# A change to a kernel

A Trainium2 kernel in raw Bass. Each change is traced through the code before it is run; then its result is given, and at the end why.

## The inputs

From the reference program:

~~~python
kernel_name = 'mk_cond_resid_d2_seqx_r2_a05498'
_drawn_inputs = setup_inputs
def setup_inputs(seed: int=0):
    np.random.seed(seed)
    _w = jnp.asarray
    def _rec_inputs():
        import jax
        import jax.numpy as jnp
        _rk = jax.random.key(seed)
        x = -0.000125 + 0.9999 * jax.random.normal(jax.random.fold_in(_rk, 1), (32, 128, 512), jnp.float32)
        _lenS = 128 - jax.random.randint(jax.random.fold_in(_rk, 7), (32,), 0, max(1, 128 // 4) + 1, jnp.int32)
        _lenS2 = 128 - jax.random.randint(jax.random.fold_in(_rk, 8), (32,), 0, max(1, 128 // 4) + 1, jnp.int32)
        cond_1024 = -0.00493535 + 1.00056 * jax.random.normal(jax.random.fold_in(_rk, 11), (32, 512), jnp.float32)
        return (x, cond_1024)
    x, cond_1024 = _rec_inputs()
    def _L0_cond_setup():
        import jax, jax.numpy as jnp
        import numpy as np
        N, T, D, H = (64, 256, 512, 512)
        key = jax.random.key(seed)
        k1, k2, k3, k4 = jax.random.split(key, 4)
        x = jax.random.normal(k1, (N, T, D), dtype=jnp.float32)
        h0 = jax.random.normal(k2, (N, H), dtype=jnp.float32)
        Wx = jax.random.normal(k3, (D, H), dtype=jnp.float32) / np.sqrt(D)
        Wh = jax.random.normal(k4, (H, H), dtype=jnp.float32) / np.sqrt(H)
        b = jnp.zeros((H,), dtype=jnp.float32)
        return {'x': x, 'h0': h0, 'Wx': Wx, 'Wh': Wh, 'b': b}
    _L0_cond_all = _L0_cond_setup()
    _L0_cond_in = {k: v for k, v in _L0_cond_all.items() if k in ('Wx', 'Wh', 'b')}
    del _L0_cond_all
    def _L1_cond_setup():
        import jax, jax.numpy as jnp
        import numpy as np
        import math
        N, T, D, H = (64, 256, 512, 512)
        key = jax.random.key(seed)
        k1, k2, k3, k4 = jax.random.split(key, 4)
        x = jax.random.normal(k1, (N, T, D), dtype=jnp.float32)
        h0 = jax.random.normal(k2, (N, H), dtype=jnp.float32)
        Wx = jax.random.normal(k3, (D, 4 * H), dtype=jnp.float32) / math.sqrt(D)
        Wh = jax.random.normal(k4, (H, 4 * H), dtype=jnp.float32) / math.sqrt(H)
        b = jnp.zeros((4 * H,), dtype=jnp.float32)
        return {'x': x, 'h0': h0, 'Wx': Wx, 'Wh': Wh, 'b': b}
    _L1_cond_all = _L1_cond_setup()
    _L1_cond_in = {k: v for k, v in _L1_cond_all.items() if k in ('Wx', 'Wh', 'b')}
    del _L1_cond_all
    return {'x': x, 'cond_1024': cond_1024, 'L0_cond_Wx': _L0_cond_in['Wx'], 'L0_cond_Wh': _L0_cond_in['Wh'], 'L0_cond_b': _L0_cond_in['b'], 'L1_cond_Wx': _L1_cond_in['Wx'], 'L1_cond_Wh': _L1_cond_in['Wh'], 'L1_cond_b': _L1_cond_in['b']}
def setup_inputs(seed=0):
    import zlib
    import numpy as np
    out = dict(_drawn_inputs(seed))
    spreads = {'L0_cond_b': (0.0, 0.1), 'L1_cond_b': (0.0, 0.295)}
    factors = {}
    for name, (base, spread) in spreads.items():
        noise = np.random.default_rng([zlib.crc32(name.encode()), seed]).standard_normal(out[name].shape)
        drawn = base * np.exp(spread * noise) if base else spread * noise
        out[name] = jnp.asarray(drawn.astype(out[name].dtype))
    for name, factor in factors.items():
        out[name] = (out[name] * factor).astype(out[name].dtype)
    return out
~~~

## The kernel

This version passes the check below. Parts that the changes do not touch are left out, as marked.

~~~python
from contextlib import ExitStack
import concourse.bass as bass
from concourse import mybir
ALU = mybir.AluOpType
ACT = mybir.ActivationFunctionType
F32 = mybir.dt.float32
F16 = mybir.dt.float16
BF16 = mybir.dt.bfloat16
I32 = mybir.dt.int32
P = 128
TG = 4
DMA = 16
LAG = 7
NX = 8
N0 = 2
S1 = 6
G1 = S1 // TG
# ... lines 18 to 23 stand in the diff
def rnn_lstm_kernel(nc, x, h0, WxR, WhR, bR, WxL, WhL, bL, out):
    B, T, D = x.shape
    H = WhR.shape[0]
    J = H // P
    G = WhL.shape[1] // H
    GH = G * H
    GU = G * P
    NG = T // TG
    assert D == H and B * J == P and TG * B == P and J == TG and GU == 512 and B == 32
    ctx = ExitStack()
    with ctx:
# ... lines 35 to 43 left out
        wxl = [[sb(f"wxl_hi{k}", [P, GH], F16) for k in range(J)], [sb(f"wxl_lo{k}", [P, GH], F16) for k in range(J)]]
        wr_raw = [sb("whr_raw", [P, J * H]), sb("wxr_raw", [P, J * H])]
        wr = [[sb(f"whr_{part}", [P, J * H], F16) for part in ("hi", "lo")], [sb(f"wxr_{part}", [P, J * H], F16) for part in ("hi", "lo")]]
        bias_l = sb("bias_l", [P, GU])
        bias_r_0 = sb("bias_r_and_zeros", [P, 2 * P])
        bias_r = bias_r_0[:, 0:P]
        xb = [sb(f"xb{i}", [P, TG, P]) for i in range(NX)]
        xT = [sb(f"xT{i}", [P, J, TG, B]) for i in range(2)]
# ... lines 52 to 62 left out
        gates = sb("gates", [P, GU])
# ... lines 64 to 90 left out
        g_inverses = sb("g_inverses", [P, 6, NG])
# ... lines 92 to 96 left out
        g_scale, g_scale_r = g_inverses[:, 1:3, :], g_inverses[:, 4:6, :]
        OF_H, OF_X = 0, 1
# ... lines 99 to 107 left out
        yA = [wr_raw[OF_H][:, i * 8 * P:(i + 1) * 8 * P].rearrange("p (a k q b) -> p a k q b", a=8, k=2, q=2) for i in range(2)]
        yS = [[wxl_raw[0][:, (2 * part + i) * 448:(2 * part + i + 1) * 448].bitcast(F16) for i in range(2)] for part in (0, 1)]
        peak_row, peak_largest, peak_wide = wxl_raw[2][0:1, 0:4 * P], wxl_raw[2][0:1, 4 * P:4 * P + 4], wxl_raw[3][:, 0:4]
        HALF = 2 * P
# ... lines 112 to 170 left out
        y_split = sem("y_split")
# ... lines 172 to 176 left out
        y_blocks = sem("y_blocks")
# ... lines 178 to 188 left out
        lstm_mm = sem("lstm_product")
        lstm_if_mm = sem("lstm_product_of_i_and_f")
        lstm_pre = sem("lstm_preactivation")
        l_seeded = sem("lstm_bias_in_place")
        lstm_act = sem("lstm_activation")
        lstm_fc = sem("lstm_products_of_c")
        lstm_c = sem("lstm_c")
        lstm_h = sem("lstm_h")
# ... lines 197 to 202 left out
        stored = sem("out_stored")
        stored_by_act = sem("out_stored_by_scalar")
        END = T + LAG
# ... lines 206 to 211 left out
        BATCHES = [(G1, 3)] + [(g, 4) for g in range(4, NG, 4)]
        BY_PRODUCT = 3
        BATCH_AT = [SCALE_AT[OF_X], 12] + [TG * g - 6 for g, _ in BATCHES[2:BY_PRODUCT]] + [TG * g - 7 for g, _ in BATCHES[BY_PRODUCT:]]
# ... lines 215 to 217 left out
        TURN_X_AT.update({4 * g - 4: g for g in range(3, NG)})
        PEAK_AT = {4 * g - 19: [g] for g in range(8, NG)}
# ... lines 220 to 222 left out
        PEAK_ON_ACT_AT = {3: [1], 7: [2], 8: [3], 9: [4], 10: [5, 6, 7]}
        W_BOUND_AT = {1: [(OF_H, 0)], 2: [(OF_H, 1)], 3: [(OF_H, 2)], 4: [(OF_H, 3)], 6: [(OF_X, 0)], 7: [(OF_X, 1), (OF_X, 2)], 8: [(OF_X, 3)]}
        W_HIGH_AT = {5: [(OF_H, 0)], 6: [(OF_H, 1), (OF_H, 2)], 7: [(OF_H, 3)], 9: [(OF_X, 1), (OF_X, 2)], 10: [(OF_X, 3)]}
        W_HIGH_LATE_AT = {8: [(OF_X, 0)]}
# ... lines 227 to 233 stand in the diff
        Y_HALVES_AT.update({4 * g + 4: g for g in range(G1 + 1, G2)})
        T_ORDER = (1, 3, 2, 4)
        T_MADE_AT = {14 + i: range(3 * i, min(32, 3 * i + 3)) for i in range(11)}
        T_HIGH_AT = {k: [(T_ORDER[i // 2], i % 2)] for i, k in enumerate((17, 18, 19, 21, 22, 23, 24, 25))}
        T_LOW_AT = T_HIGH_AT
        TURN_FIRST = range(R0, S2 + LAG - 1)
# ... lines 240 to 244 left out
            return EXCHANGE[OF_X] + i
        def group_scales(eng, g):
            eng.wait_ge(scale_step, X_STEPS * (batch_of(g) + 1))
        def y_turned(g):
# ... lines 249 to 255 stand in the diff
        def gates_psum(s, half):
            if s < S3:
                return ps_l[s % 4][:, half * HALF:(half + 1) * HALF]
            return ps_l[(s - S2) // 2 % 2 * 2 + half][:, s % 2 * HALF:(s % 2 + 1) * HALF]
        def y_splits(s):
            return s // TG - G1 + 1 if s < S2 else G2 - G1 + (s - S2) // 2 + 1
# ... lines 262 to 265 left out
            dst, src = [v[:, rows:2 * rows].rearrange("p (k m n) -> p k m n", k=J // 2, m=2) for v in (halves, whole)]
            return [(halves[:, 0:rows], whole[:, 0:rows])] + [(dst[:, :, 1 - m, :], src[:, :, m, :]) for m in (0, 1)]
        def first_in_halves(g):
            return max(0, S1 - TG * g)
        def in_halves(v, g):
# ... lines 271 to 280 stand in the diff
        raw = [whl_raw, wxl_raw]
        split = [whl, wxl]
        def wait(eng, s, value):
            if value > 0:
                eng.wait_ge(s, value)
# ... lines 286 to 292 stand in the diff
        def unscale_l(s):
            g, _ = group(s)
            return 1.0 if s < N0 else m_unscale[:, :] if s < S1 else unscale[:, g:g + 1]
        def sliced_dram(t, first):
            v = t.rearrange("b t (j u) -> j b t u", j=J)
            return [v[j, :, first:first + TG, :] for j in range(J)]
# ... lines 299 to 302 left out
        def quarter(j):
            return slice(j * B, (j + 1) * B)
        def input_product_done(eng, s):
            if s == 0:
                eng.wait_ge(lstm_mm, 1)
            elif s > 0:
# ... lines 309 to 317 stand in the diff
                eng.dma_start(xb[g % NX][quarter(j), :, :], src).then_inc(x_in[g % NX], DMA)
        @block.sync
        def _(sp):
            def load_chunk(dst, w, k, loaded, behind):
                sp.wait_ge(behind, DMA)
                sp.dma_start(dst, chunk_rows(w, k)).then_inc(loaded, DMA)
            load_x(sp, 0)
            sp.dma_start(wr_raw[OF_X][:, :], WxR.rearrange("(p k) n -> p (k n)", k=J)).then_inc(s_wr[OF_X], DMA)
            sp.dma_start(wr_raw[OF_H][:, :], WhR.rearrange("(p k) n -> p (k n)", k=J)).then_inc(s_wr[OF_H], DMA)
            load_chunk(whl_raw[0][:, :], WhL, 0, s_whl[0], s_wr[OF_X])
            load_chunk(whl_raw[1][:, :], WhL, 1, s_whl[1], s_wr[OF_H])
            load_x(sp, 1)
# ... lines 330 to 335 left out
            load_x(sp, 2)
            sp.wait_ge(s_wxl[2], DMA)
            load_x(sp, 3)
            for g in range(4, NX):
                load_x(sp, g)
            def peaks_to_row(i):
                first, count = BATCHES[i]
                sp.wait_ge(x_peaked, first + count - G1)
                if i == BY_PRODUCT:
                    sp.wait_ge(t_split, 8)
                wait(sp, row_reduced, i - BY_PRODUCT)
                sp.dma_start(peak_row,
                             peaks[:, X_PEAK + first:X_PEAK + first + count]).then_inc(row_loaded, DMA)
            def peaks_to_all(i):
                n = i - BY_PRODUCT
                sp.wait_ge(row_reduced, n + 1)
                wait(sp, scale_step, X_STEPS * (i - 1) + 1 if n > 0 else 0)
                sp.dma_start(peak_wide, peak_largest.unsqueeze(1).broadcast_to([1, P, 4])).then_inc(wide_loaded, DMA)
            for g in range(NG - 1):
# ... lines 355 to 357 left out
                sp.wait_ge(out_done, TG * (g + 1))
                for j, dst in enumerate(sliced_dram(out, g * TG)):
                    sp.dma_start(dst, xb[g % NX][quarter(j), :, :]).then_inc(stored, DMA)
                if g + NX < NG:
                    sp.wait_ge(stored, DMA * J * (g + 1))
                    load_x(sp, g + NX)
            sp.wait_ge(out_done, T - 1)
# ... lines 365 to 374 stand in the diff
            pool.wait_ge(ident_zero, 1)
            nc.gpsimd.affine_select(out=ident[:, :], in_=ident[:, :], compare_op=ALU.not_equal, fill=1.0, base=0,
                                    pattern=[[-1, P]], channel_multiplier=1).then_inc(ident_done, 1)
            nc.gpsimd.memset(ones[:, :], 1.0).then_inc(ones_done, 1)
            nc.gpsimd.memset(bias_r_0[:, P:2 * P], 0.0).then_inc(bias_r_zeros, 1)
            def add_out(s):
                g, t = group(s)
                pool.wait_ge(lstm_h, s + 1)
                if N0 <= s + 1 < T:
                    pool.wait_ge(lstm_lo, s + 2 - N0)
                nc.gpsimd.tensor_tensor(xb[g % NX][:, t, :], xb[g % NX][:, t, :], h_l[s % 2][:, :], ALU.add).then_inc(out_done, 1)
            def add_y(r):
                g, t = group(r)
# ... lines 388 to 392 left out
                nc.gpsimd.tensor_tensor(xb[g % NX][:, t, :], xb[g % NX][:, t, :], h_r[r % 2][:, :], ALU.add).then_inc(y_done, 1)
# ... lines 394 to 396 left out
            def t_piece(i):
                n, chunk, cols = T_ORDER[i // 8], i % 8 // 4, i % 4 * HALF
# ... lines 399 to 409 left out
                nc.gpsimd.tensor_tensor(dst, a, b, ALU.subtract).then_inc(t_made, 1)
            def constants():
                pool.wait_ge(t_split, 4)
                nc.gpsimd.memset(zeros, 0.0).then_inc(const_done, 1)
                nc.gpsimd.tensor_tensor(bias_diff, bias_l[:, 0:HALF], bias_l[:, HALF:GU], ALU.subtract).then_inc(const_done, 1)
            def y_block(s, out, a, b, op):
                y = yA[s // TG % 2][:, :, :, s % TG // 2, :]
                nc.gpsimd.tensor_tensor(y[:, out, :, :], y[:, a, :, :], y[:, b, :, :], op).then_inc(y_blocks, 1)
            def y_in_blocks(s):
                done = 4 * ((s - S2) // 2)
# ... lines 420 to 422 left out
                pool.wait_ge(y_blocks, done + 1)
                y_block(s, 5, 4, 2, ALU.subtract)
                pool.wait_ge(y_blocks, done + 3)
# ... lines 426 to 432 left out
            def add_yT(r):
                g, t = group(r)
                if g >= G2:
                    if t == 0:
# ... lines 437 to 440 left out
                        else:
                            pool.wait_ge(y_split, y_splits(4 * (g - 1) - 1))
                    first = 0 if t % 2 else 2
                    pool.wait_ge(rnn_hT, r + 2)
                    nc.gpsimd.tensor_tensor(yA[g % 2][:, first:first + 2, :, t // 2, :],
# ... lines 446 to 448 left out
                if t == 0:
                    pool.wait_ge(x_turned, g + 1)
                    if g == 2:
                        pool.wait_ge(lstm_mm, N0)
                        pool.wait_ge(w_split[OF_H], 1)
                    if g == 3:
                        input_product_done(pool, TG - 1)
                    if g == 4:
                        input_product_done(pool, S1 - 1)
                        pool.wait_ge(y_split, 1)
                    if g >= 5:
                        pool.wait_ge(y_split, g - 1 - G1)
                pool.wait_ge(rnn_hT, r + 2)
                nc.gpsimd.tensor_tensor(y_turned(g)[:, :, t, :], xT[g % 2][:, :, t, :], hT_r[:, :, :], ALU.add).then_inc(yT_done, 1)
            for k in range(END):
                if 0 <= k - LAG < T - 1:
                    add_out(k - LAG)
                if R0 <= k < RS:
                    add_bias_r16(k)
                for i in T_MADE_AT.get(k, []):
                    t_piece(i)
                if k == CONST_AT:
# ... lines 471 to 477 stand in the diff
                    add_y(k)
        @block.scalar
        def _(act):
            act.dma_start(h0n[:, :], h0.rearrange("b (j u) -> j b u", j=J)).then_inc(s_h0, DMA)
            act.dma_start(bias_rows_r, bR.rearrange("(j u) -> j u", j=J)).then_inc(s_bias_r, DMA)
            act.dma_start(bias_rows_l.rearrange("j (g u) -> j g u", g=G),
                          bL.rearrange("(g j u) -> j g u", g=G, j=J)).then_inc(s_bias_l, DMA)
            act.wait_ge(ones_done, 1)
            nc.scalar.activation(table_first[:, :], ones[:, 0:1], ACT.Sigmoid)
            act.wait_ge(bias_mm, 1)
            nc.scalar.activation(bias_r, ps_l[2][:, 0:P], ACT.Copy).then_inc(bias_done, 1)
            def bias_of_l():
                act.wait_ge(bias_mm, 2)
                nc.scalar.activation(bias_l[:, :], ps_l[1][:, :], ACT.Copy).then_inc(bias_done, 1)
            def seed_step_0():
                act.wait_ge(bias_done, 2)
                act.wait_ge(banks_written, 1)
                nc.scalar.activation(ps_l[0][:, :], bias_l[:, :], ACT.Copy).then_inc(l0_seeded, 1)
            def x16_hi(g):
                act.wait_ge(x_turned, g + 1)
                group_scales(act, g)
                if g - 2 >= RG:
                    act.wait_ge(x_mm, TG * (g - 1))
                nc.scalar.activation(x16[0][g % 2][:, :, :], xT[g % 2][:, :, :, :].rearrange("p k t b -> p k (t b)"), ACT.Copy,
                                     scale=g_scale_r[:, OF_X, g:g + 1]).then_inc(x16_high, 1)
            def y_scale(g):
                first, end = N0 if g == 0 else 0, min(TG, S1 - TG * g)
                act.wait_ge(yT_done, TG * g + end)
                act.wait_ge(m_step, 2)
                y = y_turned(g)[:, :, first:end, :]
                nc.scalar.activation(y, y, ACT.Copy, scale=m_scale[:, :]).then_inc(y_scaled, 1)
            def y_hi(g):
                act.wait_ge(yT_done, TG * (g + 1))
                group_scales(act, g)
                if g == G1:
                    act.wait_ge(lstm_mm, N0)
                    act.wait_ge(w_split[OF_H], J)
                if g - 2 >= G1:
                    input_product_done(act, TG * (g - 1) - 1)
                nc.scalar.activation(in_halves(y16[0][g % 2], g), in_f32(g), ACT.Copy,
                                     scale=g_scale[:, OF_X, g:g + 1]).then_inc(y_high, 1)
# ... lines 519 to 529 stand in the diff
                act.wait_ge(y_split, y_splits(TG * 2))
                if n == 4:
                    act.wait_ge(r_split, 6)
                    act.wait_ge(x_mm, R0)
                nc.scalar.activation(tw[n][0][:, chunk, :], t_block(n, chunk), ACT.Copy,
                                     scale=w_scale[:, OF_X:OF_X + 1]).then_inc(t_high, 1)
            def zero_first(p):
                s = pair_step(p)
                act.wait_ge(const_done, 2)
                sums_taken(act, s - 3)
                nc.scalar.activation(gates_psum(s, 0), zeros, ACT.Copy).then_inc(a_zeroed, 1)
            def bias_second(p):
                s = pair_step(p)
                sums_taken(act, s - 3)
                g, _ = group(s)
                nc.scalar.activation(gates_psum(s + 1, 1), bias_l[:, HALF:GU], ACT.Copy,
                                     scale=g_inverses[:, 0, g:g + 1]).then_inc(b_biased, 1)
            def copy_m1(p):
                s = pair_step(p)
                act.wait_ge(m1_mm, p + 1)
                nc.scalar.activation(gates_psum(s, 1), gates_psum(s, 0), ACT.Copy).then_inc(m1_copied, 1)
            def copy_m7(p):
                s = pair_step(p)
                act.wait_ge(m5_mm, p + 1)
                nc.scalar.activation(gates_psum(s + 1, 0), gates_psum(s + 1, 1), ACT.Copy).then_inc(m7_copied, 1)
            def take_u2(p):
                s = pair_step(p)
                g, _ = group(s)
                act.wait_ge(m6_mm, p + 1)
                wait(act, in_21_done, p)
                nc.scalar.activation(u2, gates_psum(s, 1), ACT.Copy, scale=unscale[:, g:g + 1]).then_inc(u2_out, 1)
            def take_u4(p):
                s = pair_step(p)
                g, _ = group(s)
                act.wait_ge(m5_mm, p + 1)
                sums_taken(act, s - 3)
                nc.scalar.activation(in_22[p % 2], gates_psum(s, 1), ACT.Copy, scale=unscale[:, g:g + 1]).then_inc(u4_out, 1)
            def weight_bound(of, k):
                act.wait_ge((s_whl, s_wxl)[of][k], DMA)
                nc.scalar.activation(split[of][1][k][:, :].bitcast(BF16), raw[of][k][:, :], ACT.Abs,
                                     accum_out=peaks[:, J * of + k:J * of + k + 1]).then_inc(w_peaked[of], 1)
            def peak_by_act(g):
# ... lines 572 to 574 left out
                else:
                    act.wait_ge(w_split[OF_H], J)
                    act.wait_ge(lstm_mm, N0)
# ... lines 578 to 580 left out
            def rnn_weight_bound():
                act.wait_ge(s_wr[OF_H], DMA)
                nc.scalar.activation(wr[OF_H][1][:, :].bitcast(BF16), wr_raw[OF_H][:, :], ACT.Abs,
                                     accum_out=peaks[:, R_PEAK + OF_H:R_PEAK + OF_H + 1]).then_inc(r_peaked, 1)
            def weight_high(of, k):
                act.wait_ge(w_step[of], W_STEPS)
                nc.scalar.activation(split[of][0][k][:, :], raw[of][k][:, :], ACT.Copy,
                                     scale=w_scale[:, of:of + 1]).then_inc(w_high[of], 1)
            def rnn_weight_high(of):
                act.wait_ge(r_step, R_STEPS)
                for dst, src in r_parts(wr[of][0], wr_raw[of]):
                    nc.scalar.activation(dst, src, ACT.Copy, scale=r_scale[:, of:of + 1]).then_inc(r_high[of], 1)
            def other_half_out(r):
# ... lines 594 to 597 left out
                nc.scalar.activation(xr[r % 2][64:128, :], ps_r[r % 2][0:64, P:2 * P], ACT.Copy,
                                     scale=unscale_r[0:64, g:g + 1]).then_inc(r16_out, 1)
            def seed_f32(r):
# ... lines 601 to 603 left out
                nc.scalar.activation(ps_r[r % 2][:, 0:P], bias_r, ACT.Copy).then_inc(r_seeded, 1)
            def seed_r(r):
# ... lines 606 to 610 left out
                nc.scalar.activation(ps_r[r % 2][:, 0:2 * P], bias_r_0[:, :], ACT.Copy,
                                     scale=g_inverses[:, 3, g:g + 1]).then_inc(r_seeded, 1)
            def rnn_h_hi(r):
                g = (r + 1) // TG
# ... lines 615 to 617 left out
                nc.scalar.activation(hT_r_hi[:, :, :], hT_r[:, :, :], ACT.Copy, scale=g_scale_r[:, OF_H, g:g + 1]).then_inc(rnn_hi, 1)
            def seed_l(s):
                g, _ = group(s)
                if s == N0:
                    act.wait_ge(bias_done, 2)
                    act.wait_ge(m_step, 2)
                sums_taken(act, s - 4)
                if s >= S1:
                    group_scales(act, g)
                nc.scalar.activation(ps_l[s % 4][:, :], bias_l[:, :], ACT.Copy,
                                     scale=m_scale[:, :] if s < S1 else g_inverses[:, 0, g:g + 1]).then_inc(l_seeded, 1)
            def gates_from_psum(s):
                act.wait_ge(lstm_mm, s + 1)
                wait(act, lstm_h, s)
                sums = ps_l[s % 4]
                nc.scalar.activation(gates[:, 0:2 * P], sums[:, 0:2 * P], ACT.Sigmoid, scale=unscale_l(s)).then_inc(lstm_act, 1)
                nc.scalar.activation(gates[:, 3 * P:GU], sums[:, 3 * P:GU], ACT.Tanh, scale=unscale_l(s)).then_inc(lstm_act, 1)
                nc.scalar.activation(gates[:, 2 * P:3 * P], sums[:, 2 * P:3 * P], ACT.Sigmoid, scale=unscale_l(s)).then_inc(lstm_act, 1)
            def gate_values(s):
                act.wait_ge(lstm_pre, 2 * (s - S2) + 1)
                nc.scalar.activation(gates[:, 0:2 * P], pre_l[:, 0:2 * P], ACT.Sigmoid).then_inc(lstm_act, 1)
# ... lines 639 to 644 stand in the diff
            def rnn_tanh(r):
                if r < R0:
                    act.wait_ge(rnn_mm, r + 1)
                else:
                    act.wait_ge(rnn_pre, r + 1 - R0)
                wait(act, y_done, r - 1)
                nc.scalar.activation(h_r[r % 2][:, :], ps_r[r % 2][:, 0:P] if r < R0 else pre_r[:, :], ACT.Tanh).then_inc(rnn_h, 1)
            for k in range(END):
                n, t = k // TG, k % TG
# ... lines 654 to 659 stand in the diff
                        zero_first(pair_at(k))
                    if pair_at(k - 1) is not None and k - LAG + 2 < S3:
                        take_u2(pair_at(k - 1))
# ... lines 663 to 668 stand in the diff
                        seed_l(k - LAG + 2)
                    for n_t, chunk in T_HIGH_AT.get(k, []):
                        t_block_high(n_t, chunk)
                    for of, chunk in W_HIGH_AT.get(k, []):
# ... lines 673 to 679 left out
                if S2 <= k - 3 < T and k % 2:
                    y_pair_hi(k - 3)
                if R0 <= k < T:
# ... lines 683 to 685 left out
                if k < T:
# ... lines 687 to 701 left out
                if RS <= k + 2 < T:
                    seed_r(k + 2)
                if R0 - 1 <= k < T - 1:
# ... lines 705 to 707 left out
                if k == LAG - 1:
                    seed_l(N0)
# ... lines 710 to 714 left out
                    for of, chunk in W_HIGH_AT.get(k, []):
                        weight_high(of, chunk)
                    for of, chunk in W_BOUND_AT.get(k, []):
                        weight_bound(of, chunk)
# ... lines 719 to 726 stand in the diff
            dve.wait_ge(ident_done, 1)
            nc.vector.tensor_copy(spread_j.rearrange("p (j b) -> p j b", j=J),
                                  ident[0:J, 0:J].unsqueeze(2).broadcast_to([J, J, B])).then_inc(spread_j_done, 1)
            def start_state():
                dve.wait_ge(s_h0, DMA)
                nc.vector.transpose(hT_r[:, :, :], by_chunk(h0n[:, :])).then_inc(rnn_hT, 1)
                nc.vector.transpose(h0T[:, :].rearrange("p (k b) -> p k b", k=J), by_chunk(h0n[:, :])).then_inc(h0_turned, 1)
            def turn_x(g):
                x_loaded(dve, g)
                if g >= 2:
                    dve.wait_ge(yT_done, TG * (g - 1))
                    if g - 2 <= RG:
                        dve.wait_ge(x_mm, min(R0, TG * (g - 1)))
                    if g - 2 >= RG:
                        dve.wait_ge(x16_split, g - 1 - RG)
                nc.vector.transpose(xT[g % 2][:, :, :, :].rearrange("p k t b -> p t k b"),
                                    xb[g % NX][:, :, :].rearrange("p t (l k) -> p t k l", k=J)).then_inc(x_turned, 1)
            def x16_lo(g):
                dve.wait_ge(x16_high, g - RG + 1)
                nc.vector.scalar_tensor_tensor(out=x16[1][g % 2][:, :, :],
                                               in0=xT[g % 2][:, :, :, :].rearrange("p k t b -> p k (t b)"),
                                               scalar=g_scale_r[:, OF_X, g:g + 1], in1=x16[0][g % 2][:, :, :],
                                               op0=ALU.mult, op1=ALU.subtract).then_inc(x16_split, 1)
            def peak_of_x(g):
                x_loaded(dve, g)
                if g == 8:
                    dve.wait_ge(x_peaked, g - G1)
                nc.vector.tensor_reduce(peaks[:, X_PEAK + g:X_PEAK + g + 1], xb[g % NX][:, :, :].rearrange("p t u -> p (t u)"),
                                        mybir.AxisListType.X, ALU.max, apply_absolute_value=True).then_inc(x_peaked, 1)
# ... lines 756 to 763 stand in the diff
                                               scalar=g_scale[:, OF_X, g:g + 1], in1=in_halves(y16[0][g % 2], g),
                                               op0=ALU.mult, op1=ALU.subtract).then_inc(y_split, 1)
            def spread(exchange, n):
                dve.wait_ge(peaks_T, exchange + 1)
# ... lines 768 to 771 left out
                nc.vector.tensor_scalar(peak_diag[0:n, 0:n], ident[0:n, 0:n], peak_col[0:n, :], None, ALU.mult).then_inc(peaks_diag, 1)
            def unit_and_products(first, inverse_h, inverse_x, scale, least, done, steps):
                unit = factors[:, first:first + 1]
                nc.vector.tensor_scalar(unit, inverse_h, inverse_x, least, ALU.max, ALU.mult).then_inc(done, 1)
                dve.wait_ge(done, steps + 1)
                nc.vector.tensor_scalar(factors[:, first + 1:first + 3], scale[:, :], unit, None, ALU.mult).then_inc(done, 1)
            def weight_scale(of):
                col, done = slice(of, of + 1), w_step[of]
# ... lines 780 to 785 left out
                nc.vector.tensor_reduce(w_peak[:, col], bounds, mybir.AxisListType.X, ALU.max).then_inc(done, 1)
                dve.wait_ge(done, 1)
                nc.vector.tensor_scalar(w_peak[:, col], w_peak[:, col], 2.0 ** -60, None, ALU.max).then_inc(done, 1)
                dve.wait_ge(done, 2)
                nc.vector.tensor_scalar(w_power[:, col].bitcast(I32), w_peak[:, col].bitcast(I32), 0x7F800000, None,
                                        ALU.bitwise_and).then_inc(done, 1)
                dve.wait_ge(done, 3)
                nc.vector.tensor_scalar(w_inverse[:, col], w_power[:, col], 2.0 ** -12, None, ALU.mult).then_inc(done, 1)
                dve.wait_ge(done, 4)
                nc.vector.reciprocal(w_scale[:, col], w_inverse[:, col]).then_inc(done, 1)
                dve.wait_ge(done, 5)
                if of == OF_H:
                    nc.vector.tensor_scalar(m_unscale[:, :], w_inverse[:, 0:1], 2.0 ** -14, None, ALU.mult).then_inc(m_step, 1)
                    dve.wait_ge(m_step, 1)
                    nc.vector.reciprocal(m_scale[:, :], m_unscale[:, :]).then_inc(m_step, 1)
            def lstm_unit():
                done = w_step[OF_X]
                dve.wait_ge(peaks_all, EXCHANGE[OF_X] + 1)
                nc.vector.tensor_reduce(wxl_bound[:, 0:1], ps_pk[:, P:P + J], mybir.AxisListType.X, ALU.max).then_inc(done, 1)
                dve.wait_ge(done, W_STEPS + 1)
                nc.vector.tensor_scalar(wxl_bound[:, 1:2], wxl_bound[:, 0:1], 2.0 ** -60, 2.0 ** -12, ALU.max, ALU.mult).then_inc(done, 1)
                dve.wait_ge(done, W_STEPS + 2)
                nc.vector.tensor_scalar(wxl_bound[:, 2:3].bitcast(I32), wxl_bound[:, 1:2].bitcast(I32), 0x7F800000, None,
                                        ALU.bitwise_and).then_inc(done, 1)
                dve.wait_ge(done, W_STEPS + 3)
# ... lines 811 to 824 left out
            def x_power(i):
# ... lines 826 to 835 left out
                dve.wait_ge(done, X_STEPS * i + 1)
                nc.vector.tensor_scalar(g_power[:, cols].bitcast(I32), g_bound[:, cols].bitcast(I32), 0x7F800000, None,
                                        ALU.bitwise_and).then_inc(done, 1)
            def reduce_row(i):
                n = i - BY_PRODUCT
                dve.wait_ge(row_loaded, DMA * (n + 1))
                wait(dve, wide_loaded, DMA * n)
                nc.vector.tensor_reduce(peak_largest, peak_row.rearrange("o (p c) -> o c p", c=4), mybir.AxisListType.X,
                                        ALU.max).then_inc(row_reduced, 1)
            def x_products(i):
# ... lines 846 to 851 left out
                nc.vector.tensor_tensor(g_products[:, :, cols], g_power[:, cols].unsqueeze(1).broadcast_to(shape),
                                        factors[:, :].unsqueeze(2).broadcast_to(shape), ALU.mult).then_inc(scale_step, 1)
            def x_inverses(i):
# ... lines 855 to 857 left out
                nc.vector.reciprocal(g_inverses[:, :, cols], g_products[:, :, cols]).then_inc(scale_step, 1)
            def rnn_weight_peak():
                dve.wait_ge(s_wr[OF_X], DMA)
                nc.vector.tensor_reduce(peaks[:, R_PEAK + OF_X:R_PEAK + OF_X + 1], wr_raw[OF_X][:, :], mybir.AxisListType.X, ALU.max,
                                        apply_absolute_value=True).then_inc(r_peaked, 1)
            def rnn_weight_low(of):
                dve.wait_ge(r_high[of], 3)
                for (dst, src), (high, _) in zip(r_parts(wr[of][1], wr_raw[of]), r_parts(wr[of][0], wr_raw[of])):
                    nc.vector.scalar_tensor_tensor(out=dst, in0=src, scalar=r_scale[:, of:of + 1],
                                                   in1=high, op0=ALU.mult, op1=ALU.subtract).then_inc(r_split, 1)
            def weight_low(of, k):
                dve.wait_ge(w_high[of], k + 1)
                nc.vector.scalar_tensor_tensor(out=split[of][1][k][:, :], in0=raw[of][k][:, :], scalar=w_scale[:, of:of + 1],
                                               in1=split[of][0][k][:, :], op0=ALU.mult, op1=ALU.subtract).then_inc(w_split[of], 1)
            def t_block_low(n, chunk):
                dve.wait_ge(t_high, 2 * T_ORDER.index(n) + chunk + 1)
                nc.vector.scalar_tensor_tensor(out=tw[n][1][:, chunk, :], in0=t_block(n, chunk), scalar=w_scale[:, OF_X:OF_X + 1],
                                               in1=tw[n][0][:, chunk, :], op0=ALU.mult, op1=ALU.subtract).then_inc(t_split, 1)
            def sums_with_bias(s):
                if s < S3:
                    dve.wait_ge(lstm_mm, s + 1)
                else:
                    dve.wait_ge(lstm_if_mm, s - S3 + 1)
                added = [bias_l[:, 0:HALF], bias_l[:, HALF:GU]]
                if s % 2:
                    p = (s - S2) // 2
                    added = [in_21[p % 2], in_22[p % 2]]
                    dve.wait_ge(in_21_done, p + 1)
                    dve.wait_ge(u4_out, p + 1)
                for half in (0, 1):
                    if half == 1 and s >= S3:
                        dve.wait_ge(lstm_mm, s + 1)
                    nc.vector.scalar_tensor_tensor(out=pre_l[:, half * HALF:(half + 1) * HALF], in0=gates_psum(s, half),
# ... lines 891 to 897 stand in the diff
                    dve.wait_ge(c_zero, 1)
                wait(dve, lstm_c, s)
                nc.vector.tensor_tensor(fc[:, :], gates[:, P:2 * P], c[:, :], ALU.mult).then_inc(lstm_fc, 1)
                dve.wait_ge(lstm_act, 4 * s + 2)
                nc.vector.tensor_tensor(ig[:, :], gates[:, 0:P], gates[:, 3 * P:GU], ALU.mult).then_inc(lstm_fc, 1)
                dve.wait_ge(lstm_fc, 2 * s + 2)
                nc.vector.tensor_tensor(c[:, :], fc[:, :], ig[:, :], ALU.add).then_inc(lstm_c, 1)
            def hidden(s):
                n, m = s + 1, s + 2 - N0
                dve.wait_ge(lstm_act, 4 * s + 4)
                if N0 <= n < T:
                    factor = 2.0 ** 14 if n < S1 else g_scale[:, OF_H, n // TG:n // TG + 1]
# ... lines 910 to 912 left out
                    nc.vector.scalar_tensor_tensor(out=h_hi[:, :], in0=gates[:, 2 * P:3 * P], scalar=factor, in1=tanh_c[:, :],
                                                   op0=ALU.mult, op1=ALU.mult).then_inc(lstm_hi, 1)
                    dve.wait_ge(lstm_hi, m)
                    dve.wait_ge(lstm_mm, n)
                    nc.vector.transpose(hT_hi[:, :, :], by_chunk(h_hi[:, :])).then_inc(lstm_hT_hi, 1)
                wait(dve, out_done, s - 1)
                if n == T:
                    dve.wait_ge(y_done, T)
                nc.vector.tensor_tensor(h_l[s % 2][:, :], gates[:, 2 * P:3 * P], tanh_c[:, :], ALU.mult).then_inc(lstm_h, 1)
                if n < N0:
                    dve.wait_ge(lstm_h, n)
                    nc.vector.transpose(hT_l[:, :, :], by_chunk(h_l[s % 2][:, :])).then_inc(lstm_hT, 1)
                elif n == T:
                    g, t = group(s)
                    dve.wait_ge(lstm_h, n)
                    dve.wait_ge(out_done, s)
                    nc.vector.tensor_tensor(xb[g % NX][:, t, :], xb[g % NX][:, t, :], h_l[s % 2][:, :], ALU.add).then_inc(out_done, 1)
                else:
                    dve.wait_ge(lstm_h, n)
                    wait(dve, lstm_hT_lo, m - 1)
                    nc.vector.scalar_tensor_tensor(out=h_lo[:, :], in0=h_l[s % 2][:, :], scalar=factor, in1=h_hi[:, :],
                                                   op0=ALU.mult, op1=ALU.subtract).then_inc(lstm_lo, 1)
                    dve.wait_ge(lstm_lo, m)
                    nc.vector.transpose(hT_lo[:, :, :], by_chunk(h_lo[:, :])).then_inc(lstm_hT_lo, 1)
            def rnn_add_r16(r):
# ... lines 938 to 942 left out
                nc.vector.scalar_tensor_tensor(out=pre_r[:, :], in0=ps_r[r % 2][:, 0:P], scalar=unscale_r[:, g:g + 1],
                                               in1=xr[r % 2][:, :], op0=ALU.mult, op1=ALU.add).then_inc(rnn_pre, 1)
            def rnn_h_lo(r):
                g, n = (r + 1) // TG, r + 2 - R0
                dve.wait_ge(rnn_hi, n)
                nc.vector.scalar_tensor_tensor(out=hT_r_lo[:, :, :].rearrange("p k b -> p (k b)"),
# ... lines 949 to 951 left out
                                               op0=ALU.mult, op1=ALU.subtract).then_inc(rnn_lo, 1)
# ... lines 953 to 1029 left out
        def _(pe):
            def gate_slice(w, j):
                return w[:, :].rearrange("p (g j u) -> p j g u", j=J, u=P)[:, j, :, :]
# ... lines 1033 to 1056 left out
            def recurrent_l(s):
                if s < N0:
# ... lines 1059 to 1063 left out
                    last.then_inc(lstm_mm, 1)
# ... lines 1065 to 1077 left out
                last.then_inc(lstm_mm, 1)
            def recurrent_halves(s):
                m = s + 1 - N0
                def parts_of(half, *parts):
                    for h_part, w_part in parts:
                        for k in range(J):
                            for j in range(J):
                                last = nc.tensor.matmul(gates_psum(s, half)[quarter(j), :], (hT_hi, hT_lo)[h_part][:, k, :],
                                                        gate_slice(whl[w_part][k], j)[:, 2 * half:2 * half + 2, :], start=False,
                                                        stop=(h_part == 1 and k == J - 1), skip_group_check=True)
# ... lines 1088 to 1092 left out
                parts_of(0, (1, 0)).then_inc(lstm_if_mm, 1)
                parts_of(1, (1, 0)).then_inc(lstm_mm, 1)
            def product_l(s):
                g, t = group(s)
                pe.wait_ge(l_seeded, s - N0 + 1)
                if s < S1:
                    if s == N0 or t == 0:
                        pe.wait_ge(y_scaled, g + 1)
                    for k in range(J):
                        for j in range(J):
                            last = nc.tensor.matmul(ps_l[s % 4][quarter(j), :], y_turned(g)[:, k, t, :], gate_slice(wxl_raw[k], j),
                                                    start=False, stop=False, skip_group_check=True)
# ... lines 1105 to 1108 left out
                if s == S1 or t == 0:
                    pe.wait_ge(y_split, g - G1 + 1)
                for y_part, w_part in ((0, 0), (0, 1), (1, 0)):
                    for k in range(J):
                        for j in range(J):
# ... lines 1114 to 1119 stand in the diff
                block = {1: 1, 2: 2, 3: 6, 4: 0, 5: 3, 6: 4, 7: 5}[n]
                at = gates_psum(*{1: (s, 0), 2: (s, 0), 3: (s, 1), 5: (s, 1), 6: (s, 1), 4: (s + 1, 0), 7: (s + 1, 1)}[n])
                for y_part, w_part, k in parts:
                    stationary = yS[y_part][g % 2].rearrange("p (a k q b) -> p a k q b", a=7, k=2, q=2)[:, block, k, t // 2, :]
                    if n == 1:
                        weights = wxl[w_part][k][:, 0:GH // 2]
                    elif n == 2:
                        weights = wxl[w_part][2 + k][:, 0:GH // 2]
                    elif n == 3:
                        weights = wxl[w_part][2 + k][:, GH // 2:GH]
                    else:
                        weights = tw[{4: 4, 5: 1, 6: 2, 7: 3}[n]][w_part][:, k, :]
                    weights = weights.rearrange("p (g j u) -> p j g u", g=2, j=J)
                    for j in range(J):
                        last = nc.tensor.matmul(at[quarter(j), :], stationary, weights[:, j, :, :], start=False,
                                                stop=(y_part == 1 and k == 1), skip_group_check=True)
                if done is not None:
                    last.then_inc(done, 1)
            ALL = [(0, 0, 0), (0, 0, 1), (0, 1, 0), (0, 1, 1), (1, 0, 0), (1, 0, 1)]
            def pair_first(p):
                s = pair_step(p)
                pe.wait_ge(y_split, y_splits(s))
# ... lines 1142 to 1166 left out
            def product_r(r):
                g, t = group(r)
                if r == 0:
                    pe.wait_ge(s_wr[OF_X], DMA)
# ... lines 1171 to 1173 left out
                for k in range(J):
                    for j in range(J):
                        last = nc.tensor.matmul(ps_r[r % 2][quarter(j), 0:P], xT[g % 2][:, k, t, :],
                                                wr_raw[OF_X][:, k * H + j * P:k * H + (j + 1) * P], start=False, stop=False,
                                                skip_group_check=True)
                last.then_inc(x_mm, 1)
            def recurrent_r(r):
# ... lines 1181 to 1183 left out
                for k in range(J):
                    for j in range(J):
                        last = nc.tensor.matmul(ps_r[r % 2][quarter(j), 0:P], hT_r[:, k, :],
                                                wr_raw[OF_H][:, k * H + j * P:k * H + (j + 1) * P], start=False, stop=(k == J - 1),
                                                skip_group_check=True)
# ... lines 1189 to 1206 left out
            def product_r16(r):
# ... lines 1208 to 1216 left out
                for x_part, w_part in ((0, 0), (0, 1), (1, 0)):
                    for k in (0, 1):
                        for p in (0, 1):
                            for c in (0, 1):
                                last = nc.tensor.matmul(ps_r[r % 2][quarter(2 * p + c), 0:2 * P],
# ... lines 1222 to 1224 left out
                                                        skip_group_check=(r >= RS))
# ... lines 1226 to 1258 left out
            for k in range(END):
# ... lines 1260 to 1308 left out
                    recurrent_r(LAG)
                    step_0_input(3)
                    for chunk in (1, 2, 3):
                        step_1_input(chunk)
                if N0 <= k - LAG + 2 < S1:
# ... lines 1314 to 1319 stand in the diff
                    pair_second(pair_at(k - 1))
                if k >= IN_PAIRS:
                    next_product_r(k + 1)
                if LAG < k < R0:
                    recurrent_r(k)
                if R0 <= k < T:
# ... lines 1326 to 1350 left out
~~~

## The check

Each version is built for the chip and then run in the instruction-level simulator with its race detector on. The run must end, and the outputs must be finite and agree with the reference within bounds. A version can fail by a data race, a semaphore race, a deadlock, NaN or inf, wrong values, a read of memory that it has not written, or a refusal by the build. The simulator fills memory that was never written with NaN and refuses most reads of bytes that still belong to an earlier tile. The race detector takes semaphore waits and drains, with what follows from them, as order. Queue order serves between TensorE's matmuls and transposes, except in the row-tile case below; on another engine it does not order a compute instruction's write after an earlier compute instruction's read, whatever the distance. It also counts as data races, when nothing orders them, two engines on one PSUM bank and 32-partition quadrant, reads included; two matmuls from different row tiles of one tiling mode into one bank and quadrant; and two Pool instructions in which different Q7 cores both read or both write the same 16 partitions, the cores being counted from each operand's start partition. A wait on an engine's compute instruction covers its earlier compute instructions. Most reads of SBUF or PSUM bytes last written under another tensor's name are refused, padding included.

## Change 1, to the kernel above

~~~diff
--- before.py
+++ after.py
@@ -18,6 +18,8 @@
 S2 = 20
 G2 = S2 // TG
 S3 = 120
+S4 = 124
+G4 = S4 // TG
 R0 = 14
 RG = R0 // TG
 RS = R0 + 2
@@ -227,7 +229,7 @@
         R_HIGH_AT = {5: OF_X, 11: OF_H}
         X16_AT = {12: RG}
         X16_AT.update({4 * g - 2: g for g in range(RG + 1, NG)})
-        LAST_PRODUCTS = 9
+        LAST_PRODUCTS = 8
         STEP_0_AT = {2: [0], 3: [1], 4: [2], 5: [3]}
         Y_SCALE_AT = {6: 0, 7: 1}
         Y_HALVES_AT = {11: G1}
@@ -249,7 +251,7 @@
             return yT[g if g < 3 else (g - 3) % 2]
         def pair_at(k):
             s = k - LAG + 3
-            return (s - S2) // 2 if S2 <= s < T and s % 2 == 0 else None
+            return (s - S2) // 2 if S2 <= s < S4 and s % 2 == 0 else None
         IN_PAIRS = S2 + LAG - 1
         def pair_step(p):
             return S2 + 2 * p
@@ -271,10 +273,12 @@
             return v[:, :, first_in_halves(g) * B:TG * B]
         def in_f32(g):
             return y_turned(g)[:, :, first_in_halves(g):TG, :].rearrange("p k t b -> p k (t b)")
-        def y_pair(v, t):
-            return v.rearrange("p (a q b) -> p a q b", q=2, b=B)[:, :, t // 2, :]
+        def y_pair(v, g, t):
+            blocks = v.rearrange("p (a q b) -> p a q b", q=2, b=B)[:, :, t // 2, :]
+            return blocks if g < G4 else blocks[:, 0:8, :]
         def y_pair_f32(g, t):
-            return yA[g % 2][:, 1:8, :, t // 2, :].rearrange("p a k b -> p (a k) b")
+            blocks = yA[g % 2][:, 1:8, :, t // 2, :] if g < G4 else yA[g % 2][:, 0:4, :, t // 2, :]
+            return blocks.rearrange("p a k b -> p (a k) b")
         def t_block(n, chunk):
             rows = wxl_raw[chunk if n in (1, 3) else 2 + chunk]
             return rows[:, 0:GH // 2] if n in (1, 4) else rows[:, GH // 2:GH]
@@ -286,7 +290,7 @@
         def group(step):
             return step // TG, step % TG
         def sums_taken(eng, s):
-            if 0 <= s < S2:
+            if 0 <= s < S2 or s >= S4:
                 eng.wait_ge(lstm_act, 4 * s + 3)
             elif s >= S2:
                 eng.wait_ge(lstm_pre, 2 * (s - S2 + 1))
@@ -309,9 +313,9 @@
                 eng.wait_ge(xl_mm, s)
         def x_loaded(eng, g):
             eng.wait_ge(x_in[g % NX], DMA * J * (g // NX + 1))
-        def store_last(eng, j):
-            done = stored if j < 2 else stored_by_act
-            eng.dma_start(sliced_dram(out, T - TG)[j][:, TG - 1, :], xb[(NG - 1) % NX][quarter(j), TG - 1, :]).then_inc(done, DMA)
+        def store_last(eng, j, done):
+            eng.dma_start(out.rearrange("b t (j u) -> j t b u", j=J)[j:j + 2, T - 1, :, :],
+                          xb[(NG - 1) % NX][j * B:(j + 2) * B, TG - 1, :]).then_inc(done, DMA)
         block = ctx.enter_context(nc.Block())
         def load_x(eng, g):
             for j, src in enumerate(sliced_dram(x, g * TG)):
@@ -365,10 +369,9 @@
             for j, dst in enumerate(sliced_dram(out, T - TG)):
                 sp.dma_start(dst[:, 0:TG - 1, :], xb[(NG - 1) % NX][quarter(j), 0:TG - 1, :]).then_inc(stored, DMA)
             sp.wait_ge(out_done, T)
-            for j in (0, 1):
-                store_last(sp, j)
-            sp.wait_ge(stored, DMA * (J * (NG + 1) - 2))
-            sp.wait_ge(stored_by_act, 2 * DMA)
+            store_last(sp, 0, stored)
+            sp.wait_ge(stored, DMA * (J * NG + 1))
+            sp.wait_ge(stored_by_act, DMA)
         @block.gpsimd
         def _(pool):
             nc.gpsimd.memset(ident[:, :], 0.0).then_inc(ident_zero, 1)
@@ -471,7 +474,7 @@
                     constants()
                 if pair_at(k - 1) is not None:
                     add_in_21(pair_at(k - 1))
-                if S2 <= k - 2 < T and k % 2 == 0:
+                if S2 <= k - 2 < S4 and k % 2 == 0:
                     y_in_blocks(k - 2)
                 if k < T:
                     add_yT(k)
@@ -519,11 +522,12 @@
             def y_pair_hi(s):
                 g, t = group(s)
                 act.wait_ge(yT_done, s + 2)
-                act.wait_ge(y_blocks, 4 * ((s - S2) // 2 + 1))
+                if s < S4:
+                    act.wait_ge(y_blocks, 4 * ((s - S2) // 2 + 1))
                 group_scales(act, g)
                 act.wait_ge(t_split, 4)
                 wait(act, pair_mm, (s - S2) // 2 - 3)
-                nc.scalar.activation(y_pair(yS[0][g % 2], t), y_pair_f32(g, t), ACT.Copy,
+                nc.scalar.activation(y_pair(yS[0][g % 2], g, t), y_pair_f32(g, t), ACT.Copy,
                                      scale=g_scale[:, OF_X, g:g + 1]).then_inc(y_high, 1)
             def t_block_high(n, chunk):
                 act.wait_ge(t_made, 8 * T_ORDER.index(n) + 4 * (chunk + 1))
@@ -639,6 +643,20 @@
                 act.wait_ge(lstm_pre, 2 * (s - S2) + 2)
                 nc.scalar.activation(gates[:, 3 * P:GU], pre_l[:, 3 * P:GU], ACT.Tanh).then_inc(lstm_act, 1)
                 nc.scalar.activation(gates[:, 2 * P:3 * P], pre_l[:, 2 * P:3 * P], ACT.Sigmoid).then_inc(lstm_act, 1)
+            def seed_halves(s):
+                g, _ = group(s)
+                sums_taken(act, s - 3 - s % 2)
+                for half in (0, 1):
+                    nc.scalar.activation(gates_psum(s, half), bias_l[:, half * HALF:(half + 1) * HALF], ACT.Copy,
+                                         scale=g_inverses[:, 0, g:g + 1]).then_inc(l_seeded, 1)
+            def gates_from_halves(s):
+                act.wait_ge(lstm_h, s)
+                act.wait_ge(lstm_if_mm, s - S3 + 1)
+                nc.scalar.activation(gates[:, 0:2 * P], gates_psum(s, 0), ACT.Sigmoid, scale=unscale_l(s)).then_inc(lstm_act, 1)
+                act.wait_ge(lstm_mm, s + 1)
+                sums = gates_psum(s, 1)
+                nc.scalar.activation(gates[:, 3 * P:GU], sums[:, P:2 * P], ACT.Tanh, scale=unscale_l(s)).then_inc(lstm_act, 1)
+                nc.scalar.activation(gates[:, 2 * P:3 * P], sums[:, 0:P], ACT.Sigmoid, scale=unscale_l(s)).then_inc(lstm_act, 1)
             def cell_tanh(s):
                 act.wait_ge(lstm_c, s + 1)
                 nc.scalar.activation(tanh_c[:, :], c[:, :], ACT.Tanh).then_inc(lstm_act, 1)
@@ -654,6 +672,8 @@
                 if 0 <= k - LAG:
                     if k - LAG < S2:
                         gates_from_psum(k - LAG)
+                    elif k - LAG >= S4:
+                        gates_from_halves(k - LAG)
                     else:
                         gate_values(k - LAG)
                     if pair_at(k) is not None:
@@ -663,6 +683,9 @@
                     cell_tanh(k - LAG)
                     if pair_at(k - 1) is not None and k - LAG + 2 >= S3:
                         take_u2(pair_at(k - 1))
+                    if S4 <= k - LAG + 3 < T and (k - LAG + 3) % 2 == 0:
+                        seed_halves(k - LAG + 3)
+                        seed_halves(k - LAG + 4)
                     if k - LAG + 3 < S1:
                         seed_l(k - LAG + 3)
                     if S1 <= k - LAG + 2 < S2:
@@ -719,8 +742,7 @@
                 if k == R_SCALE_AT - 1:
                     rnn_weight_bound()
             act.wait_ge(out_done, T)
-            for j in (2, 3):
-                store_last(act, j)
+            store_last(act, 2, stored_by_act)
         @block.vector
         def _(dve):
             nc.vector.memset(c[:, :], 0.0).then_inc(c_zero, 1)
@@ -756,8 +778,8 @@
             def y_pair_lo(s):
                 g, t = group(s)
                 dve.wait_ge(y_high, y_splits(s))
-                nc.vector.scalar_tensor_tensor(out=y_pair(yS[1][g % 2], t), in0=y_pair_f32(g, t), scalar=g_scale[:, OF_X, g:g + 1],
-                                               in1=y_pair(yS[0][g % 2], t), op0=ALU.mult, op1=ALU.subtract).then_inc(y_split, 1)
+                nc.vector.scalar_tensor_tensor(out=y_pair(yS[1][g % 2], g, t), in0=y_pair_f32(g, t), scalar=g_scale[:, OF_X, g:g + 1],
+                                               in1=y_pair(yS[0][g % 2], g, t), op0=ALU.mult, op1=ALU.subtract).then_inc(y_split, 1)
             def y_lo(g):
                 dve.wait_ge(y_high, g - G1 + 1)
                 nc.vector.scalar_tensor_tensor(out=in_halves(y16[1][g % 2], g), in0=in_f32(g),
@@ -891,7 +913,7 @@
                                                    scalar=unscale_l(s),
                                                    in1=added[half], op0=ALU.mult, op1=ALU.add).then_inc(lstm_pre, 1)
             def cell(s):
-                if s >= S2:
+                if S2 <= s < S4:
                     sums_with_bias(s)
                 dve.wait_ge(lstm_act, 4 * s + 1)
                 if s == 0:
@@ -1114,6 +1136,19 @@
                             last = nc.tensor.matmul(ps_l[s % 4][quarter(j), :], y16[y_part][g % 2][:, k, t * B:(t + 1) * B],
                                                     gate_slice(wxl[w_part][k], j), start=False, stop=False, skip_group_check=True)
                 last.then_inc(xl_mm, 1)
+            def product_in_halves(s):
+                g, t = group(s)
+                pe.wait_ge(y_split, y_splits(s))
+                pe.wait_ge(l_seeded, S2 - N0 + 2 * (s - s % 2 - S4 + 2))
+                blocks = [y.rearrange("p (a k q b) -> p a k q b", a=7, k=2, q=2)[:, 0 if t % 2 else 2:, :, t // 2, :]
+                          for y in (yS[0][g % 2], yS[1][g % 2])]
+                for y_part, w_part in ((0, 0), (0, 1), (1, 0)):
+                    for half in (0, 1):
+                        for k in range(J):
+                            for j in range(J):
+                                nc.tensor.matmul(gates_psum(s, half)[quarter(j), :], blocks[y_part][:, k // 2, k % 2, :],
+                                                 gate_slice(wxl[w_part][k], j)[:, 2 * half:2 * half + 2, :],
+                                                 start=False, stop=False, skip_group_check=True)
             def block_product(p, n, parts, done=None):
                 s = pair_step(p)
                 g, t = group(s)
@@ -1314,6 +1349,8 @@
                     product_l(k - LAG + 2)
                 if S1 <= k - LAG + 1 < S2:
                     product_l(k - LAG + 1)
+                if S4 <= k - LAG + 2 < T:
+                    product_in_halves(k - LAG + 2)
                 if pair_at(k - 2) is not None:
                     pair_last(pair_at(k - 2))
                 if pair_at(k - 1) is not None:
~~~

### Trace

1. Hunks in order.
- `S4 = 124`, `G4 = 31`: new constants.
- `LAST_PRODUCTS` goes from 9 to 8.
- `pair_at` stops at S4.
- `y_pair` and `y_pair_f32` take eight blocks for g = 31 (yS, yA).
- `sums_taken` uses `lstm_act` for s >= 124.
- `store_last` becomes one DMA per 64 partitions (`stored`, `stored_by_act`).
- `y_in_blocks` stops at S4, and `y_pair_hi` drops its `y_blocks` wait there.
- `seed_halves` and `gates_from_halves` are new on ScalarE (banks ps_l, `l_seeded`, `lstm_act`).
- `cell` skips `sums_with_bias` from S4.
- `product_in_halves` is new on TensorE.

2. Pair range. `s = k - LAG + 3` is k - 4, so pairs run over s = 20, 22, ..., 122, with p = 0..51. The last pair is tested at k = 126, 127 and 128 (`pair_at(k)`, `pair_at(k - 1)`, `pair_at(k - 2)`). Steps 124 to 127, all in group 31, need another source for seed, input product and gates. The recurrent part is `recurrent_halves`, used from S3 = 120. `lstm_if_mm` counts s - S3 + 1, which is 5 for s = 124.

3. Does the block layout agree? `add_yT` sets `first = 0 if t % 2 else 2` and writes yA[first:first+2]. Odd steps therefore fill a = 0, 1 and even steps a = 2, 3. `yA[g % 2][:, 0:4, :, t // 2, :]` gives 4 x 2 = 8 blocks of 32. In yA the a stride is 128 and the k stride 64, so `(a k)` merges. yS has 448 fp32 = 896 fp16 = 14 blocks x 2 x 32, and `blocks[:, 0:8, :]` is its a = 0..3. `product_in_halves` slices from 0 for odd t and from 2 for even t, then takes `[k // 2, k % 2]`, so k = 0..3 maps to chunks 0..3. This matches the pair code: block 1 of yS is yA[2], multiplied by `wxl[w_part][k]`, hence the even step's chunks 0 and 1.

4. Do the yS and yA slots get reused too early? For s = 124 the wait is `pair_mm` >= 52 - 3 = 49, so pairs 0..48 are done; the earlier user of yS[.][1] with t//2 = 0 is s = 116, p = 48. For s = 126 the value is 50, covering p = 49 (s = 118). Both are covered, and 52 pairs make 50 reachable. For yA[1], `add_yT` waits for `y_splits(4 * 30 - 1)`, the last split of group 29. Blocks 0..3 are produced by `add_yT` alone, and `yT_done >= s + 2` (126, then 128) covers both steps, so dropping `y_blocks` loses nothing.

5. Counts. `y_splits(124)` = 5 - 1 + 52 + 1 = 57: four whole groups, 52 pairs, then s = 124. For 126 it is 58. `y_pair_hi` still runs for `k - 3 < T`, at k = 127 and 129. The call site of `y_pair_lo` is left out, but the diff does not touch it; the removed `pair_first` needed those splits one PE iteration earlier than `product_in_halves`, at k = 129 and 131, does now.

`l_seeded`: `seed_l` serves s = 2..19, 18 increments. `seed_halves(124)` and `(125)` add four, giving 22; the wait for s = 124 or 125 is 18 + 2 * 2 = 22. For 126 and 127 it is 18 + 2 * 4 = 26. Exact.

6. Seeds against the banks. With `(s - S2) // 2 % 2 * 2 + half`, steps 120/121 and 124/125 use banks 0 and 1; 122/123 and 126/127 use banks 2 and 3. `seed_halves(124)` runs at ScalarE k = 128 with `sums_taken(121)`: `lstm_pre` >= 204, after VectorE's last read of 121 and so after its matmuls. For 125, s - 3 - 1 is also 121. For 126 and 127 the value is `lstm_pre` >= 208, and 104 steps x 2 = 208 exist. The seeds are safe.

7. Can ScalarE read bank 0 of step 124 while TensorE writes step 125 into the same bank? `product_in_halves(125)` is at PE k = 130. The call line of `recurrent_halves` is left out; step 124's recurrence is likely in k = 130 after that product, or in k = 131. The product of 125 is then earlier in the PE queue, where matmuls complete in order, and the wait on `lstm_if_mm` covers it. After that increment step 124 writes only half 1, bank 1. The recurrence of 125 needs `hT_hi`, which follows `lstm_act` >= 4 * 124 + 4, so all three gate reads are over. Products of 126 and 127 go to banks 2 and 3, and the same argument holds there.

8. Written bits and values. All new matmuls have `start=False`, and the banks' columns were last accumulated by steps 120..123, so the bits stay set; the Trainium skill's PSUM page says that ScalarE writes do not change them and that a matmul then adds onto the seed. The seed is bias times `g_inverses[:, 0, 31]`, as in `seed_l` for S1 and later; y is scaled by `g_scale[:, OF_X, 31]` and `unscale_l` undoes it. Half 1 holds gates 2 and 3: `sums[:, P:2 * P]` goes to `gates[:, 3 * P:GU]` and `sums[:, 0:P]` to `gates[:, 2 * P:3 * P]`. Correct. `group_scales` for group 31 was waited at k = 127 on the same engine, before k = 128.

Are `wxl[.][0]` and `[1]`, second halves, still intact at 124? Pairs do not read them. The definition of tw and the constants is left out. The waits shown (`t_split`, `y_split`, `r_split`, `x_mm`) point to raw buffers, and no printed line writes wxl after `weight_low`.

9. Gates and counts for ScalarE. `gates_from_halves` writes gates after `lstm_h` >= s, which follows every VectorE read of gates for s - 1. It increments `lstm_act` three times in the order i/f, g, o, and `cell_tanh` is the fourth; `cell` waits for 4s + 1 and 4s + 2, `hidden` for 4s + 4. All agree. `lstm_pre` stops at 208, and no printed wait asks for more.

10. Progress at the end. PE k = 129 needs ScalarE k = 128, which needs step 121; PE k = 131 needs ScalarE k = 130, which needs step 123's recurrence. Neither is circular.

11. Stores. `[2, 32, 128]` on DRAM is copied from `[64, 128]` in SBUF; the same kind of pairing stands in `act.dma_start(h0n[:, :], h0.rearrange("b (j u) -> j b u", j=J))`. SP counts 31 * 4 + 4 + 1 = 129 DMAs, and `DMA * (J * NG + 1)` is 129 * 16. ScalarE does one DMA, and the wait is `DMA`. Partitions 0..63 and 64..127 match j = 0, 1 and 2, 3.

12. `LAST_PRODUCTS`: its uses are left out. A cycle or a missing wait there cannot be shown from printed lines.

13. Weighing. No printed line leads to a failure. The riskiest new access is ScalarE's read of bank 0 beside the neighbouring step's product, closed by `act.wait_ge(lstm_if_mm, s - S3 + 1)` with the product earlier in the PE queue. The remaining doubt is the unseen use of `LAST_PRODUCTS` and the place of tw. The forecast is a pass.

Verdict before the run: it passes the check (chance of passing: 83 in 100).

### Result

The version passed the check. It also gave the right result on a Trainium2 chip.

## Why change 1 passed

A near version failed with a data race:

~~~text
PsumBankConflict: PSUM bank conflict (core 0): PE WRITE(ps_l0) and the earlier Activation WRITE(ps_l0) both use PSUM bank 0, partitions 0-31, and nothing orders them: the earlier instruction is Activation instruction #1548 and engine PE is only synchronized with Activation instructions through #1547.
Prior Instruction I-5989 : ACT Activation wait:S[lstm_preactivation]>=204 out=[dt.float32@ps_l0_set+256:[[512, 128], [1, 256]]] in=[dt.float32@bias_l_set:[[512, 128], [1, 256]], 0, dt.float32@g_inverses_set+31:[[192, 128], [1, 1]], 0] func=ActivationFunctionType.Copy  update:S[lstm_bias_in_place]++1
[cut]
~~~

From that version to this one:

~~~diff
--- before.py
+++ after.py
@@ -1140,5 +1140,5 @@
                 g, t = group(s)
                 pe.wait_ge(y_split, y_splits(s))
-                pe.wait_ge(l_seeded, S2 - N0 + 2 * (s - S4 + 1))
+                pe.wait_ge(l_seeded, S2 - N0 + 2 * (s - s % 2 - S4 + 2))
                 blocks = [y.rearrange("p (a k q b) -> p a k q b", a=7, k=2, q=2)[:, 0 if t % 2 else 2:, :, t // 2, :]
                           for y in (yS[0][g % 2], yS[1][g % 2])]
~~~

Steps 124 and 125 share PSUM banks. By `(s - S2) // 2 % 2 * 2 + half`, half 0 of both lies in bank 0 and half 1 of both in bank 1, with only `s % 2 * HALF` setting the columns apart. The checker and the PSUM page both forbid two engines on one bank and quadrant at once, even at disjoint columns. The seeds of both steps must therefore be ordered against the products of the pair in the same bank; here they end before the first product of the pair begins.

ScalarE issues four seeds per pair, after 18 increments of `l_seeded` by `seed_l`. `pe.wait_ge(l_seeded, S2 - N0 + 2 * (s - s % 2 - S4 + 2))` asks for 22 at 124 and 125, and 26 at 126 and 127, so it covers all four.

The near version asked for `S2 - N0 + 2 * (s - S4 + 1)`, which is 20 at step 124: after the 18, only that step's own two seeds. The message fits the third. It is an Activation write at `ps_l0_set+256`, waiting for `lstm_preactivation` >= 204, which is `seed_halves(125)`, half 0. TensorE was synchronized only through #1547, the instruction before #1548. The TensorE write is likely the first product of step 124.

The later gate reads of step 124 are ordered by `lstm_if_mm` and `lstm_mm`, provided the product of 125 stands earlier in the TensorE queue.

The trace in hindsight. The forecast was right. Step 5 decided it: 18 seeds, then 22 for steps 124 and 125 and 26 for 126 and 127, all recounted as correct. It called the count exact without saying why step 124 must also wait for the seeds of 125; step 6 listed the shared banks but ordered the seeds only against earlier steps. The hazard of the near version was thus covered by the number, not by a stated reason. 

Step 7 rested on the left-out call of `recurrent_halves`, step 8 on the left-out definition of `tw`, and step 12 on the left-out uses of `LAST_PRODUCTS`. The pass settles these three doubts for the simulator, and the right result was also seen on the chip.

To carry over. When a change lets two steps share a PSUM bank by columns, check that the wait before the first matmul counts the other engine's writes for both steps, except a write that itself waits for the matmuls, because disjoint columns of one bank and quadrant still conflict.
